# Ordering of the split-and-transpose staging of x in the vector engine's prologue of a hand-synchronised LSTM with residual

A Trainium2 kernel in raw Bass, reviewed for correctness before it was run.

## The reference

~~~python
import numpy as np
import jax
import jax.numpy as jnp
def _softmax(x, axis=-1):
    return jax.nn.softmax(x, axis=axis)
def _gelu(x):
    return jax.nn.gelu(x, approximate=True)
def _silu(x):
    return jax.nn.silu(x)
def _sigmoid(x):
    return jax.nn.sigmoid(x)
def _layernorm(x, axis=-1, eps=1e-05):
    m = jnp.mean(x, axis=axis, keepdims=True)
    v = jnp.var(x, axis=axis, keepdims=True)
    return (x - m) / jnp.sqrt(v + eps)
def _scatter_add(tgt, idx, src, axis=0):
    return tgt.at[idx].add(src)
def _segment_sum(src, seg, n):
    return jax.ops.segment_sum(src, seg, n)
kernel_name = 'mk_cond_resid_d1_seqx_r2_45fdf4'
def setup_inputs(seed: int=0):
    np.random.seed(seed)
    _w = jnp.asarray
    def _rec_inputs():
        import jax
        import jax.numpy as jnp
        _rk = jax.random.key(seed)
        x = -0.000125 + 0.9999 * jax.random.normal(jax.random.fold_in(_rk, 1), (32, 512, 512), jnp.float32)
        _lenS = 512 - jax.random.randint(jax.random.fold_in(_rk, 7), (32,), 0, max(1, 512 // 4) + 1, jnp.int32)
        _lenS2 = 512 - jax.random.randint(jax.random.fold_in(_rk, 8), (32,), 0, max(1, 512 // 4) + 1, jnp.int32)
        cond_1024 = -0.00493535 + 1.00056 * jax.random.normal(jax.random.fold_in(_rk, 11), (32, 512), jnp.float32)
        return (x, cond_1024)
    x, cond_1024 = _rec_inputs()
    def _L0_cond_setup():
        import jax, jax.numpy as jnp
        import numpy as np
        import math
        N, T, D, H = (64, 256, 512, 512)
        key = jax.random.key(seed)
        k1, k2, k3, k4 = jax.random.split(key, 4)
        x = jax.random.normal(k1, (N, T, D), dtype=jnp.float32)
        h0 = jax.random.normal(k2, (N, H), dtype=jnp.float32)
        Wx = jax.random.normal(k3, (D, 4 * H), dtype=jnp.float32) / math.sqrt(D)
        Wh = jax.random.normal(k4, (H, 4 * H), dtype=jnp.float32) / math.sqrt(H)
        b = jnp.zeros((4 * H,), dtype=jnp.float32)
        return {'x': x, 'h0': h0, 'Wx': Wx, 'Wh': Wh, 'b': b}
    _L0_cond_all = _L0_cond_setup()
    _L0_cond_in = {k: v for k, v in _L0_cond_all.items() if k in ('Wx', 'Wh', 'b')}
    del _L0_cond_all
    return {'x': x, 'cond_1024': cond_1024, 'L0_cond_Wx': _L0_cond_in['Wx'], 'L0_cond_Wh': _L0_cond_in['Wh'], 'L0_cond_b': _L0_cond_in['b']}
def reference(x, cond_1024, L0_cond_Wx, L0_cond_Wh, L0_cond_b):
    import jax
    import jax.numpy as jnp
    def _L0_cond_ref(x, h0, Wx, Wh, b):
        import jax, jax.numpy as jnp
        import numpy as np
        import math
        N, T, D, H = (64, 256, 512, 512)
        Hdim = h0.shape[1]
        c0 = jnp.zeros_like(h0)
        xW = jnp.einsum('ntd,dk->tnk', x, Wx) + b
        def step(carry, xw_t):
            prev_h, prev_c = carry
            a = xw_t + prev_h @ Wh
            i = jax.nn.sigmoid(a[:, :Hdim])
            f = jax.nn.sigmoid(a[:, Hdim:2 * Hdim])
            o = jax.nn.sigmoid(a[:, 2 * Hdim:3 * Hdim])
            g = jnp.tanh(a[:, 3 * Hdim:])
            next_c = f * prev_c + i * g
            next_h = o * jnp.tanh(next_c)
            return ((next_h, next_c), next_h)
        _, hs = jax.lax.scan(step, (h0, c0), xW)
        return jnp.transpose(hs, (1, 0, 2))
    x = x + _L0_cond_ref(x, cond_1024, L0_cond_Wx, L0_cond_Wh, L0_cond_b)
    return x
_drawn_inputs = setup_inputs
def setup_inputs(seed=0):
    import zlib
    import numpy as np
    out = dict(_drawn_inputs(seed))
    spreads = {'L0_cond_b': (0.0, 0.1)}
    factors = {}
    for name, (base, spread) in spreads.items():
        noise = np.random.default_rng([zlib.crc32(name.encode()), seed]).standard_normal(out[name].shape)
        drawn = base * np.exp(spread * noise) if base else spread * noise
        out[name] = jnp.asarray(drawn.astype(out[name].dtype))
    for name, factor in factors.items():
        out[name] = (out[name] * factor).astype(out[name].dtype)
    return out
~~~

## The kernel before

This version failed with a data race:

~~~text
RaceCondition: Single-core race (core 0)
WRITE(x_parts) without proper synchronization with prior op READ(x_parts) which is DVE instruction #8, but this WRITE is only synchronized with DVE instructions through #7.
Prior Instruction I-2238 : DVE StreamTranspose wait:S[x_lo_ready]>=1 out=[dt.float16@xT_set:[[2048, 128], [128, 8], [1, 32]]] in=[dt.float16@x_parts_set:[[256, 128], [1, 256]]]  update:S[xT_ready]++1
Current Instruction I-2239 : DVE TensorCopy out=[dt.float16@x_parts_set:[[256, 128], [1, 128]]] in=[dt.float32@x_ring_set+128:[[4096, 128], [1, 128]]]  update:S[x_hi_ready]++1
~~~

~~~python
from contextlib import ExitStack
import concourse.bass as bass
from concourse import mybir
ALU = mybir.AluOpType
ACT = mybir.ActivationFunctionType
F32 = mybir.dt.float32
F16 = mybir.dt.float16
P = 128
GATES = 4
WSCALE = 64.0
BODY = 8
SLOTS = 4
ITEM_AHEAD = 6
XT_AHEAD = 10
def lstm_residual(nc, x, h0, w_x, w_h, bias, out):
    N, T, D = x.shape
    H = h0.shape[1]
    J = D // P
    assert D == H and J * N == P and w_x.shape[1] == GATES * H
    G = GATES * P
    GROUP = P // N
    assert GROUP == J and BODY == 2 * GROUP
    RING = BODY * SLOTS
    CHUNKS = T // BODY
    TAIL = 2 * BODY
    assert T % BODY == 0 and T >= 2 * RING and XT_AHEAD < TAIL
    X_DMA = 16 * J
    MOVE_DMA = 16 * GROUP
    UNSCALE = 1.0 / WSCALE
    x_v = [x[:, :, j * P:(j + 1) * P] for j in range(J)]
    out_v = [out[:, :, j * P:(j + 1) * P] for j in range(J)]
    w_v = [w.rearrange("(j k e) g -> k j e g", j=J, k=J)[k] for w in (w_x, w_h) for k in range(J)]
    with ExitStack() as ctx:
        def sb(name, shape, dt):
            return ctx.enter_context(nc.sbuf_tensor(name, shape, dt))
        def psum(name, shape, dt):
            return ctx.enter_context(nc.psum_tensor(name, shape, dt))
        def sem(name):
            return ctx.enter_context(nc.semaphore(name))
        w_hi = sb("w_hi", [P, 2, J, J, G], F16)
        w_lo = sb("w_lo", [P, 2, J, J, G], F16)
        w_raw = sb("w_raw", [P, 2 * J, GATES * H], F32)
        bias_raw = sb("bias_raw", [P, J, G], F32)
        bias_sc = sb("bias_sc", [P, J, G], F32)
        x_ring = sb("x_ring", [P, RING * P], F32)
        h0_raw = sb("h0_raw", [P, P], F32)
        x_parts = sb("x_parts", [P, 2, P], F16)
        xT = sb("xT", [P, 2, 2, J, GROUP, N], F16)
        xw_stage = sb("xw_stage", [P, 2, G], F32)
        xw = sb("xw", [P, 2, GROUP, G], F32)
        h_hi = sb("h_hi", [P, P], F16)
        h_lo = sb("h_lo", [P, P], F16)
        h_full = sb("h_full", [P, P], F32)
        hT_hi = sb("hT_hi", [P, P], F16)
        hT_lo = sb("hT_lo", [P, P], F16)
        i_f = sb("i_f", [P, 2 * P], F32)
        g_gate = sb("g_gate", [P, P], F32)
        o_gate = sb("o_gate", [P, P], F32)
        c_state = sb("c_state", [P, P], F32)
        i_g = sb("i_g", [P, P], F32)
        f_c = sb("f_c", [P, P], F32)
        tanh_c = sb("tanh_c", [P, P], F32)
        gates = [psum(f"gates{p}", [P, G], F32) for p in range(2)]
        xw_ps = [psum(f"xw_ps{p}", [P, G], F32) for p in range(2)]
        w_loaded = [sem(f"w_loaded{n}") for n in range(2 * J)]
        bias_loaded = sem("bias_loaded")
        h0_loaded = sem("h0_loaded")
        w_hi_ready = sem("w_hi_ready")
        w_lo_ready = sem("w_lo_ready")
        bias_ready = sem("bias_ready")
        banks_open = sem("banks_open")
        c_zeroed = sem("c_zeroed")
        x_loaded = sem("x_loaded")
        out_stored = sem("out_stored")
        x_hi_ready = sem("x_hi_ready")
        x_lo_ready = sem("x_lo_ready")
        xT_ready = sem("xT_ready")
        xw_in_psum = sem("xw_in_psum")
        xw_staged = sem("xw_staged")
        xw_moved = [sem(f"xw_moved{p}") for p in range(2)]
        seeded = sem("seeded")
        gates_ready = sem("gates_ready")
        if_ready = sem("if_ready")
        g_ready = sem("g_ready")
        o_ready = sem("o_ready")
        f_c_ready = sem("f_c_ready")
        i_g_ready = sem("i_g_ready")
        c_ready = sem("c_ready")
        tanh_c_ready = sem("tanh_c_ready")
        h_hi_ready = sem("h_hi_ready")
        h_full_ready = sem("h_full_ready")
        h_lo_ready = sem("h_lo_ready")
        hT_hi_ready = sem("hT_hi_ready")
        hT_lo_ready = sem("hT_lo_ready")
        out_ready = sem("out_ready")
        block = ctx.enter_context(nc.Block())
        def steps(eng, step):
            with eng.Fori(0, T - TAIL, BODY) as t0:
                for s in range(BODY):
                    step(t0 + s, s, TAIL)
            for t in range(T - TAIL, T):
                step(t, t % BODY, T - 1 - t)
        @block.sync
        def _(sp):
            def in_ring(j, slot):
                rows = x_ring[j * N:(j + 1) * N, bass.ds(slot * (BODY * P), BODY * P)]
                return rows.rearrange("n (t f) -> n t f", f=P)
            def load(slot, t0):
                for j in range(J):
                    sp.dma_start(in_ring(j, slot), x_v[j][:, bass.ds(t0, BODY), :]).then_inc(x_loaded, 16)
            def store(slot, t0):
                for j in range(J):
                    sp.dma_start(out_v[j][:, bass.ds(t0, BODY), :], in_ring(j, slot)).then_inc(out_stored, 16)
            def move(m, m8):
                j, group = m8 % GROUP, m8 // GROUP
                sp.wait_ge(xw_staged, m + 1)
                for r in range(GROUP):
                    sp.dma_start(xw[j * N:(j + 1) * N, group, r, :],
                                 xw_stage[r * N:(r + 1) * N, m8 % 2, :]).then_inc(xw_moved[m8 % 2], 16)
            def chunk(c, first=False, moves=BODY, loads=True):
                slot = (c + (SLOTS - 1)) % SLOTS
                t_in, t_out = (c + (SLOTS - 1)) * BODY, (c - 1) * BODY
                if not isinstance(c, int):
                    slot, t_in, t_out = sp.snap(slot), sp.snap(t_in), sp.snap(t_out)
                for s in range(BODY):
                    if s < moves:
                        move(c * BODY + s + ITEM_AHEAD, (s + ITEM_AHEAD) % BODY)
                    if s == 3 and not first:
                        sp.wait_ge(out_ready, c * BODY)
                        store(slot, t_out)
                    if s == BODY - 1 and loads:
                        if not first:
                            sp.wait_ge(out_stored, c * X_DMA)
                        load(slot, t_in)
            load(0, 0)
            for n in range(J):
                sp.dma_start(w_raw[:, n, :], w_v[n]).then_inc(w_loaded[n], 16)
            sp.wait_ge(x_loaded, X_DMA)
            load(1, BODY)
            for n in range(J, 2 * J):
                sp.dma_start(w_raw[:, n, :], w_v[n]).then_inc(w_loaded[n], 16)
            sp.wait_ge(x_loaded, 2 * X_DMA)
            load(2, 2 * BODY)
            for m in range(ITEM_AHEAD):
                move(m, m)
            chunk(0, first=True)
            with sp.Fori(1, CHUNKS - (SLOTS - 1)) as c:
                chunk(c)
            for c in range(CHUNKS - (SLOTS - 1), CHUNKS - 1):
                chunk(c, loads=False)
            chunk(CHUNKS - 1, moves=BODY - ITEM_AHEAD, loads=False)
            sp.wait_ge(out_ready, T)
            store((CHUNKS - 1) % SLOTS, T - BODY)
            sp.wait_ge(out_stored, CHUNKS * X_DMA)
        @block.gpsimd
        def _(pool):
            for j in range(J):
                pool.dma_start(h0_raw[j * N:(j + 1) * N, :], h0[:, j * P:(j + 1) * P]).then_inc(h0_loaded, 16)
            for j in range(J):
                src = bias.rearrange("(o g f) -> o g f", o=1, g=GATES)[:, :, j * P:(j + 1) * P]
                pool.dma_start(bias_raw[:, j, :].rearrange("p (g f) -> p g f", g=GATES),
                               src.broadcast_to([P, GATES, P])).then_inc(bias_loaded, 16)
        @block.tensor
        def _(pe):
            def recur(parity, k, stationary, w, last=False):
                for j in range(J):
                    mm = nc.tensor.matmul(gates[parity][j * N:(j + 1) * N, :], stationary[:, k * N:(k + 1) * N],
                                          w[:, 1, k, j, :], start=False, stop=last, skip_group_check=True)
                return mm
            def project(m8):
                j, group = m8 % GROUP, m8 // GROUP
                products = [(k, 0, w_hi) for k in range(J)] + [(k, 0, w_lo) for k in range(J)] \
                    + [(k, 1, w_hi) for k in range(J)]
                for n, (k, part, w) in enumerate(products):
                    mm = nc.tensor.matmul(xw_ps[m8 % 2][:, :],
                                          xT[:, group, part, k, :, :].rearrange("f r n -> f (r n)"),
                                          w[:, 0, k, j, :], start=(n == 0), stop=(n == len(products) - 1))
                return mm
            def step(t, s, left):
                now = t + 1 if isinstance(t, int) else pe.snap(t + 1)
                pe.wait_ge(seeded, now)
                pe.wait_ge(hT_hi_ready, now)
                for k in range(J):
                    recur(s % 2, k, hT_hi, w_hi)
                for k in range(J):
                    recur(s % 2, k, hT_hi, w_lo)
                pe.wait_ge(hT_lo_ready, now)
                for k in range(J):
                    mm = recur(s % 2, k, hT_lo, w_hi, last=(k == J - 1))
                mm.then_inc(gates_ready, 1)
                if left >= ITEM_AHEAD:
                    m8 = (s + ITEM_AHEAD) % BODY
                    if m8 % GROUP == 0:
                        pe.wait_ge(xT_ready, t + (ITEM_AHEAD + GROUP))
                    project(m8).then_inc(xw_in_psum, 1)
            pe.wait_ge(w_hi_ready, 1)
            for p in range(2):
                mm = nc.tensor.matmul(gates[p][:, :], w_hi[:, 0, 0, 0, 0:P], w_hi[:, 0, 0, 0, :],
                                      start=True, stop=True)
            mm.then_inc(banks_open, 1)
            pe.wait_ge(w_lo_ready, J)
            for m in range(ITEM_AHEAD):
                if m % GROUP == 0:
                    pe.wait_ge(xT_ready, m + GROUP)
                if m >= 2:
                    pe.wait_ge(xw_staged, m - 1)
                project(m).then_inc(xw_in_psum, 1)
            pe.wait_ge(w_lo_ready, 2 * J)
            steps(pe, step)
        @block.scalar
        def _(act):
            def seed(t, s):
                if s % GROUP == 0:
                    for p in range(2):
                        act.wait_ge(xw_moved[p], (t + GROUP) * (MOVE_DMA // 2))
                nc.scalar.activation(gates[s % 2][:, :], xw[:, s // GROUP, s % GROUP, :],
                                     ACT.Copy).then_inc(seeded, 1)
            def step(t, s, left):
                act.wait_ge(gates_ready, t + 1)
                bank = gates[s % 2]
                nc.scalar.activation(i_f[:, :], bank[:, 0:2 * P], ACT.Sigmoid,
                                     scale=UNSCALE).then_inc(if_ready, 1)
                nc.scalar.activation(g_gate[:, :], bank[:, 3 * P:4 * P], ACT.Tanh,
                                     scale=UNSCALE).then_inc(g_ready, 1)
                nc.scalar.activation(o_gate[:, :], bank[:, 2 * P:3 * P], ACT.Sigmoid,
                                     scale=UNSCALE).then_inc(o_ready, 1)
                act.wait_ge(c_ready, t + 1)
                nc.scalar.activation(tanh_c[:, :], c_state[:, :], ACT.Tanh).then_inc(tanh_c_ready, 1)
                if left >= 2:
                    seed(t + 2, (s + 2) % BODY)
            def split_hi(n):
                act.wait_ge(w_loaded[n], 16)
                src = w_raw[:, n, :].rearrange("p (g j f) -> p j g f", g=GATES, j=J)
                dst = w_hi[:, n // J, n % J, :, :].rearrange("p j (g f) -> p j g f", g=GATES)
                for j in range(J):
                    a = nc.scalar.activation(dst[:, j, :, :], src[:, j, :, :], ACT.Copy, scale=WSCALE)
                a.then_inc(w_hi_ready, 1)
            act.preload_act_table_set("sigmoid_and_others")
            for n in range(J):
                split_hi(n)
            act.wait_ge(bias_loaded, 16 * J)
            nc.scalar.activation(bias_sc[:, :, :], bias_raw[:, :, :], ACT.Copy, scale=WSCALE).then_inc(bias_ready, 1)
            for n in range(J, 2 * J):
                split_hi(n)
            act.wait_ge(banks_open, 1)
            seed(0, 0)
            seed(1, 1)
            steps(act, step)
        @block.vector
        def _(dve):
            def in_ring(t):
                return x_ring[:, bass.ds((t % RING) * P, P)]
            def prepare_x(t, s):
                count = t + 1 if isinstance(t, int) else dve.snap(t + 1)
                nc.vector.tensor_copy(x_parts[:, 0, :], in_ring(t)).then_inc(x_hi_ready, 1)
                dve.wait_ge(x_hi_ready, count)
                nc.vector.tensor_tensor(x_parts[:, 1, :], in_ring(t), x_parts[:, 0, :],
                                        ALU.subtract).then_inc(x_lo_ready, 1)
                dve.wait_ge(x_lo_ready, count)
                nc.vector.transpose(xT[:, s // GROUP, :, :, s % GROUP, :],
                                    x_parts[:, :, :].rearrange("p a (k n) -> p a k n", k=J)).then_inc(xT_ready, 1)
            def stage(m, m8):
                dve.wait_ge(xw_in_psum, m + 1)
                if not isinstance(m, int) or m >= 2:
                    dve.wait_ge(xw_moved[m8 % 2], (m - m8 % 2) * (MOVE_DMA // 2))
                nc.vector.tensor_tensor(xw_stage[:, m8 % 2, :], xw_ps[m8 % 2][:, :], bias_sc[:, m8 % GROUP, :],
                                        ALU.add).then_inc(xw_staged, 1)
            def transpose_h(ready, part, to, done, count):
                dve.wait_ge(ready, count)
                nc.vector.transpose(to[:, :], part[:, :]).then_inc(done, 1)
            def step(t, s, left):
                now = t + 1 if isinstance(t, int) else dve.snap(t + 1)
                dve.wait_ge(if_ready, now)
                nc.vector.tensor_tensor(f_c[:, :], i_f[:, P:2 * P], c_state[:, :], ALU.mult).then_inc(f_c_ready, 1)
                dve.wait_ge(g_ready, now)
                nc.vector.tensor_tensor(i_g[:, :], i_f[:, 0:P], g_gate[:, :], ALU.mult).then_inc(i_g_ready, 1)
                dve.wait_ge(f_c_ready, now)
                dve.wait_ge(i_g_ready, now)
                nc.vector.tensor_tensor(c_state[:, :], i_g[:, :], f_c[:, :], ALU.add).then_inc(c_ready, 1)
                dve.wait_ge(o_ready, now)
                dve.wait_ge(tanh_c_ready, now)
                if left:
                    nc.vector.tensor_tensor(h_hi[:, :], o_gate[:, :], tanh_c[:, :],
                                            ALU.mult).then_inc(h_hi_ready, 1)
                    transpose_h(h_hi_ready, h_hi, hT_hi, hT_hi_ready, t + 2)
                nc.vector.tensor_tensor(h_full[:, :], o_gate[:, :], tanh_c[:, :],
                                        ALU.mult).then_inc(h_full_ready, 1)
                dve.wait_ge(h_full_ready, now)
                if left:
                    nc.vector.tensor_tensor(h_lo[:, :], h_full[:, :], h_hi[:, :],
                                            ALU.subtract).then_inc(h_lo_ready, 1)
                    transpose_h(h_lo_ready, h_lo, hT_lo, hT_lo_ready, t + 2)
                if left >= ITEM_AHEAD:
                    stage(t + ITEM_AHEAD, (s + ITEM_AHEAD) % BODY)
                if left >= XT_AHEAD:
                    if (s + XT_AHEAD) % BODY == 0:
                        dve.wait_ge(x_loaded, (t + (XT_AHEAD + BODY)) * (X_DMA // BODY))
                    prepare_x(t + XT_AHEAD, (s + XT_AHEAD) % BODY)
                nc.vector.tensor_tensor(in_ring(t), in_ring(t), h_full[:, :], ALU.add).then_inc(out_ready, 1)
            def split_lo(n):
                dve.wait_ge(w_hi_ready, n + 1)
                src = w_raw[:, n, :].rearrange("p (g j f) -> p j g f", g=GATES, j=J)
                hi = w_hi[:, n // J, n % J, :, :].rearrange("p j (g f) -> p j g f", g=GATES)
                lo = w_lo[:, n // J, n % J, :, :].rearrange("p j (g f) -> p j g f", g=GATES)
                for j in range(J):
                    v = nc.vector.scalar_tensor_tensor(out=lo[:, j, :, :], in0=src[:, j, :, :], scalar=WSCALE,
                                                       in1=hi[:, j, :, :], op0=ALU.mult, op1=ALU.subtract)
                v.then_inc(w_lo_ready, 1)
            nc.vector.memset(c_state[:, :], 0.0).then_inc(c_zeroed, 1)
            dve.wait_ge(h0_loaded, 16 * J)
            nc.vector.tensor_copy(h_hi[:, :], h0_raw[:, :]).then_inc(h_hi_ready, 1)
            transpose_h(h_hi_ready, h_hi, hT_hi, hT_hi_ready, 1)
            nc.vector.tensor_tensor(h_lo[:, :], h0_raw[:, :], h_hi[:, :], ALU.subtract).then_inc(h_lo_ready, 1)
            transpose_h(h_lo_ready, h_lo, hT_lo, hT_lo_ready, 1)
            dve.wait_ge(x_loaded, X_DMA)
            for t in range(BODY):
                prepare_x(t, t)
            for n in range(J):
                split_lo(n)
            dve.wait_ge(bias_ready, 1)
            for m in range(GROUP):
                stage(m, m)
                split_lo(J + m)
            dve.wait_ge(x_loaded, 2 * X_DMA)
            for t in range(BODY, XT_AHEAD):
                prepare_x(t, t % BODY)
            for m in range(GROUP, ITEM_AHEAD):
                stage(m, m)
            dve.wait_ge(c_zeroed, 1)
            steps(dve, step)
_INS = ['x', 'cond_1024', 'L0_cond_Wx', 'L0_cond_Wh', 'L0_cond_b']
def kernel(**inputs):
    import numpy as _np
    import concourse.bacc as _bacc
    from concourse import mybir as _mybir
    from concourse.bass_utils import run_bass_kernel_spmd as _run
    nc = _bacc.Bacc("TRN2", target_bir_lowering=False, num_devices=1)
    arrays, args = {}, []
    for name in _INS:
        a = _np.ascontiguousarray(inputs[name])
        arrays[f"in_{name}_dram"] = a
        args.append(nc.dram_tensor(f"in_{name}_dram", a.shape, _mybir.dt.from_np(a.dtype), kind="ExternalInput").ap())
    o = nc.dram_tensor("out_0_dram", inputs['x'].shape, _mybir.dt.float32, kind="ExternalOutput").ap()
    lstm_residual(nc, *args, o)
    r = _run(nc, [arrays], core_ids=[0])
    return r.results[0]["out_0_dram"]
~~~

## The change

The kernel runs a 512-step LSTM, keeping fp16 hi/lo splits of x, h and the weights, projecting x six items ahead of the recurrence and adding h to x in a ring. `prepare_x` rewrites the single `x_parts` buffer for every time step and transposes it into `xT`. The change makes each prologue call of `prepare_x` wait on `xT_ready` for the previous transpose, so `x_parts` is rewritten only after that read has completed. In the main loop the same order comes from the waits already inside `step`.

~~~diff
--- before.py
+++ after.py
@@ -313,8 +313,10 @@
             nc.vector.tensor_tensor(h_lo[:, :], h0_raw[:, :], h_hi[:, :], ALU.subtract).then_inc(h_lo_ready, 1)
             transpose_h(h_lo_ready, h_lo, hT_lo, hT_lo_ready, 1)
             dve.wait_ge(x_loaded, X_DMA)
             for t in range(BODY):
+                if t:
+                    dve.wait_ge(xT_ready, t)
                 prepare_x(t, t)
             for n in range(J):
                 split_lo(n)
             dve.wait_ge(bias_ready, 1)
@@ -322,8 +324,9 @@
                 stage(m, m)
                 split_lo(J + m)
             dve.wait_ge(x_loaded, 2 * X_DMA)
             for t in range(BODY, XT_AHEAD):
+                dve.wait_ge(xT_ready, t)
                 prepare_x(t, t % BODY)
             for m in range(GROUP, ITEM_AHEAD):
                 stage(m, m)
             dve.wait_ge(c_zeroed, 1)
~~~

## The check

The check is the build for the chip, then a run in the instruction-level simulator with its race detector on. The run must end, and the outputs must be finite and agree with the reference within bounds. The ways it can end:

A. it passes
B. a data race: two accesses to the same memory (SBUF, PSUM or DRAM) that nothing orders, a PSUM bank conflict among them
C. a semaphore race: a wait that different increments can meet, or an increment or clear that is not ordered with a wait and can change what the wait sees
D. deadlock or hang: instructions wait on each other for ever, whether the build finds the cycle, the simulator stops, or the run times out
E. NaN or inf turns up in an output or on the way
F. wrong values: finite, but they differ from the reference by more than the check allows
G. a read of memory that was never written or still holds another tile's data, or an access out of bounds
H. the build refuses the kernel: no space, an operand or instruction that the hardware rules do not allow, or a check of the builder such as low-precision accumulation
I. the chip stops the program with an error

## The review, before the run

**The changed waits.** `xT_ready` rises once per `prepare_x`. Before call t it can reach exactly t, so `dve.wait_ge(xT_ready, t)` holds for t=1..7 and for 8 and 9. It cannot hang, and it covers the reported write after read.

**`x_parts` in the loop.** `prepare_x(t+10)` follows `dve.wait_ge(f_c_ready, now)`. That increment comes from a DVE instruction later than the previous step's transpose. Safe, also at t=0.

**Other DVE buffers.**
- `h_full` is last read by the ring add of step t-1. The `f_c_ready` wait of step t covers it.
- `h_hi`, `h_lo`, `f_c` and `i_g` are covered through `hT_lo_ready` → PE → `gates_ready` → ACT → `if_ready`.
- `c_state` is covered by `f_c_ready`, `tanh_c_ready` and `c_zeroed`.

**`xT`.** `prepare_x(8)` and `prepare_x(9)` overwrite group 0 after `stage(3)` saw `xw_in_psum >= 4`, so items 0..3 have been projected. In the loop, `stage(t+6)` waits for `project(t+6)` first. Safe.

**`xw_stage`, `xw`, `xw_moved`.** Each move adds 64 to its parity's semaphore. `stage(m)` waits for 64 per earlier move of that parity, so increments of two moves never mix. A seed waits for `(t+4)*32` on each parity, which covers items up to t+3. Safe.

**x ring.** There are 3+1+60=64 loads. Each reload waits for `out_stored` at `c*64`. `load(3)` follows `xw_staged >= 14`, after DVE has seen `x_loaded >= 192`. Safe.

**`xw_ps`, the doubtful place.** `project(m)` overwrites `xw_ps[m % 2]`, which `stage(m-2)` reads. The PE prologue guards this with `pe.wait_ge(xw_staged, m - 1)` for items 2..5. `step` has no such wait and relies on `hT_hi_ready`/`hT_lo_ready`.
- For t>=1 this works: `hT_hi_ready >= t+1` comes from DVE step t-1, which follows `stage(t+4)`.
- At t=0, `project(6)` writes `xw_ps[0]` and needs `stage(4)`. The h waits ask only for 1, which the h0 transposes gave long before.
- `seeded >= 1` follows `xw_moved >= 128` on both parities, so it carries only items 0..3, that is `stage(3)`.
- `w_lo_ready >= 8` ends at `split_lo(7)`. The last prologue wait on `xw_staged` is for 4.
- DVE issues `stage(4)` after `split_lo(7)`, `prepare_x(8)` and `prepare_x(9)`. The xT wait in `step` is skipped because m8=6 is not a multiple of 4.

So nothing orders PE's write by `project(6)` after DVE's read in `stage(4)`. The 48 recurrent matmuls probably delay it enough for correct values, but the quoted detector message reasons by synchronisation, not by time.

**`gates`, a second weak place.** `seed(t+2)` overwrites the bank that the `o_gate` activation of step t has just read, on the same engine. Apart from the `xw_moved` waits in every fourth seed, the only wait between is `c_ready >= t+1`. DVE issues that add after `g_ready` but before `dve.wait_ge(o_ready, now)`, so ACT is synchronised only through the `g_gate` read. The detector already rejected this kind of same-engine write after read on DVE. It comes later in time than `project(6)`.

**Accumulation onto seeds.** The `start=True` matmuls set the bits of both whole gate banks, and ACT writes leave them alone, as the Trainium skill's PSUM page states. The `start=False` matmuls therefore add to the seed. Safe.

**Layout and numerics.** The 32×32 block transposes match `(j k e) g -> k j e g`. The hi/lo products are scaled by 64 and unscaled in the activations. Bias is added once. No overflow is in sight.

**Build.** The earlier version reached simulation, and only waits were added.

Least trust: `project(m8)` in the PE `step` at t=0.

A 0.05, B 0.91, C 0.01, D 0.01, E 0.002, F 0.01, G 0.003, H 0.003, I 0.002
Forecast: B

## The result

The version failed with a data race.

~~~text
PsumBankConflict: PSUM bank conflict (core 0): PE WRITE(xw_ps0) and the earlier DVE READ(xw_ps0) both use PSUM bank 2, partitions 0-31, and nothing orders them: the earlier instruction is DVE instruction #72 and engine PE is only synchronized with DVE instructions through #65. Two engines may not access one 2048-byte PSUM bank within the same 32-partition quadrant at the same time, reads included and whether or not their bytes overlap (here partitions 0-127 on DVE and 0-127 on PE): the bank is one single-ported RAM per partition and the hardware does not arbitrate. On trn2 the NEFF runs to completion and NRT reports TRAINIUM_NC_ERROR_TYPE_PSUM_COLLISION (NRT_EXEC_COMPLETED_WITH_ERR, code 1004), a colliding read can return corrupted data and a colliding Activation or DVE write is mostly dropped; measured for every pairing of a PE write, an Activation read or write and a DVE read or write in one block, clean across quadrants and across banks. Order the two with a semaphore wait, or put them on different banks. (neuron-cc's scheduler fences such pairs, in a pass concourse does not run; Tile serializes the accesses to each PSUM bank.)
Prior Instruction I-2347 : DVE TensorTensor wait:S[xw_moved0]>=128 out=[dt.float32@xw_stage_set:[[1024, 128], [1, 512]]] in=[dt.float32@xw_ps0_set:[[512, 128], [1, 512]], dt.float32@bias_sc_set:[[2048, 128], [1, 512]]] op=AluOpType.add  update:S[xw_staged]++1
Current Instruction I-555 :  PE Matmult out=[dt.float32@xw_ps0_set:[[512, 128], [1, 512]]] in=[dt.float16@w_hi_set+1024:[[16384, 128], [1, 512]], dt.float16@xT_set+1024:[[2048, 128], [1, 128]]] start_tensor_calc=True stop_tensor_calc=False tile_size=(128, 128) tile_position=(0, 0) 
~~~

## The repair

A later version passed the same check. Against the failing version:

~~~diff
--- before.py
+++ after.py
@@ -206,6 +206,7 @@
                     pe.wait_ge(xw_staged, m - 1)
                 project(m).then_inc(xw_in_psum, 1)
             pe.wait_ge(w_lo_ready, 2 * J)
+            pe.wait_ge(xw_staged, ITEM_AHEAD)
             steps(pe, step)
         @block.scalar
         def _(act):
@@ -227,6 +228,7 @@
                 act.wait_ge(c_ready, t + 1)
                 nc.scalar.activation(tanh_c[:, :], c_state[:, :], ACT.Tanh).then_inc(tanh_c_ready, 1)
                 if left >= 2:
+                    act.wait_ge(o_ready, t + 1)
                     seed(t + 2, (s + 2) % BODY)
             def split_hi(n):
                 act.wait_ge(w_loaded[n], 16)
~~~

## Which parts matter

Each of these was run through the same check:

- only the part of the repair at lines 209 to 209 (from `steps(pe, step)`) of the failing version: failed with a data race ("RaceCondition: Single-core race (core 0) / WRITE(gates0) without proper synchronization with prior op READ(gates0) which is Activation instruction #38, but this WRITE is only synchronized with Activation instructions through #37. / Prior Instruction I-2029 : ACT Activation out=[dt.float32@o_gate_set:[[128, 128], [1, 128]]] in=[dt.float32@gates0_set+256:[[512, 128], [1, 128]], 0, 0.015625, 0] func=ActivationFunctionType.Sigmoid  update:S[o_ready]++1")
- only the part of the repair at lines 230 to 230 (from `seed(t + 2, (s + 2) % BODY)`) of the failing version: failed with a data race, as before

## Why

**The fault.** `project(m8)` writes `xw_ps[m8 % 2]`, and `stage` reads the same bank on DVE. Item m reuses the bank of item m-2, so PE must know that `stage(m-2)` has finished. The PE prologue does this for items 2 to 5 with `pe.wait_ge(xw_staged, m - 1)`. The PE `step` has no such wait, and at t=0 nothing stands in for it.

**The instruction is countable.** Counting DVE compute instructions from the start:
- `memset` is #1 and the four h0 instructions are #2 to #5.
- Eight prologue `prepare_x` calls of three instructions reach #29.
- Four `split_lo` calls of four reach #45.
- The loop of `stage(m, m)` and `split_lo(J + m)` adds five per trip and reaches #65. So #65 is the last instruction of `split_lo(7)`.
- `prepare_x(8)` and `prepare_x(9)` are #66 to #71, and `stage(4)` is #72.

The message names #72 as the read. Its wait `S[xw_moved0]>=128` is `stage`'s `(m - m8 % 2) * (MOVE_DMA // 2)` with m=4, which is 4 × 32.

The writing matmul has operands at `w_hi_set+1024` (k=0, j=2) and `xT_set+1024` (group 1, part 0, k=0), with `start_tensor_calc=True`. That is the first product of item m8=6, which PE issues in the step at t=0.

**Why PE is only at #65.** Before that matmul PE has passed these waits:
- `pe.wait_ge(w_lo_ready, 2 * J)`, met by #65.
- `hT_hi_ready` and `hT_lo_ready` for 1, met by the h0 transposes.
- `seeded` for 1. `seed(0, 0)` waits for 128 on each `xw_moved`, which covers items 0 to 3, and `stage(3)` is #61.
- In its prologue, `w_hi_ready` for 1, which ACT raises, `xT_ready` for at most 8, met by #29, and `xw_staged` for at most 4, met by #61.

The `xT_ready` wait in `step` is skipped because 6 is not a multiple of 4. At t=1 the wait for `hT_hi_ready` of 2 comes from a DVE instruction after `stage(5)`, so from there on the recurrence carries the order. Only the first step is open.

**The repair.** `pe.wait_ge(xw_staged, ITEM_AHEAD)` before `steps(pe, step)` asks for 6, which `stage(5)` supplies. It cannot be met early, since `stage(6)` needs `project(6)`, which stands after the wait. It does not hang in the passing version. Beyond earlier prologue work, its producers wait for `project(4)` and `project(5)`, earlier in PE's order, and moves 0 to 3. It orders the two accesses, so it is a cure and not a way to quiet the check.

**The second line.** `act.wait_ge(o_ready, t + 1)` does nothing for `xw_ps`: alone, it left a data race "as before". It removes a separate fault that the first line uncovers. With only the PE wait, the tool reports the write of `gates0` against ACT #38. Counting 16 + 1 + 16 weight and bias activations, then two seeds, then `i_f` (#36) and `g_gate` (#37), #38 is the `o_gate` read at t=0, and the write is `seed(2)`. ACT learns of #37 through `g_ready` and `c_ready`; DVE waits on `o_ready` only after the add that raises `c_ready`. Both lines are needed for a pass.

**What had no part in it.** The two added `xT_ready` waits do not touch `xw_ps`. They stay in the passing version, and the `x_parts` report is gone. The `xw_ps` hole was already in the version before, where the tool reported the `x_parts` race instead.

**Not settled.** The runs do not show which of the two `xw_ps0` accesses would come first on a chip, or whether they would overlap.

## On a chip

The `xw_ps0` fault can do harm: the Trainium skill's PSUM page says a PE write meeting a VectorE read in one bank and quadrant raises a collision error and the read mostly gets wrong data. By the code, a `project(6)` that ran before `stage(4)` would also lose item 4's projection, though 48 recurrent matmuls stand in front of it and no run shows the real timing. For the same-engine overwrite of `gates0` on ACT, nothing shown says whether a chip would go wrong.

## The review in hindsight

The review was right in letter and in place. The deciding step was listing the late waits PE passes before `project(6)` at t=0 and asking which DVE instruction each one proves: the h waits "ask only for 1", `seeded` "carries only items 0..3", and "`w_lo_ready >= 8` ends at `split_lo(7)`". The tool's "through #65" is exactly that last instruction, and its #72 is `stage(4)`.

It also checked t>=1 separately and saw that the recurrence closes the gap there, which confined the fault to the first step. The "second weak place", `seed(t+2)` against the `o_gate` read, was confirmed by the run with only the PE wait, and the guess that it comes after `project(6)` fits the order of the reports. No real flaw shows in the parts the runs tested.

## What to carry to other kernels

When a software pipeline has a prologue and a steady loop, check the first loop trip on its own: waits that order a reused buffer in later trips may be satisfied by prologue increments that prove much less. For each reused PSUM bank, list the waits the writer has passed and number the last instruction of the reader's engine that each one proves. After a race is fixed, look for the next one in code the fix did not touch, since here two reports in a row each hid another. In both same-engine cases here, the race detector refused a write after a read until a wait covered that very read.
